# A change to a kernel

A Trainium2 kernel in Tile. Each change is traced through the code before it is run; then its result is given, and at the end why.

## The inputs

From the reference program:

~~~python
kernel_name = 'mk_adj_ffn_d2_adj_256_47e885'
~~~

The reference program's inputs, by name, type and shape:

~~~text
x: float32 [4096, 256]
adj: float32 [4096, 4096]
L0_gnn_gcn_w: float32 [256, 256]
L0_gnn_gcn_b: float32 [256]
L0_gnn_ln_g: float32 [256]
L0_gnn_ln_b: float32 [256]
L0_gnn_w_in: float32 [256, 1024]
L0_gnn_conv_w: float32 [512, 4]
L0_gnn_conv_b: float32 [512]
L0_gnn_w_xp: float32 [512, 48]
L0_gnn_w_dt: float32 [16, 512]
L0_gnn_b_dt: float32 [512]
L0_gnn_A_log: float32 [512, 16]
L0_gnn_D_skip: float32 [512]
L0_gnn_w_out: float32 [512, 256]
L0_ffn_gate_w: float32 [256, 8]
L0_ffn_gate_b: float32 [8]
L0_ffn_W1: float32 [8, 256, 512]
L0_ffn_b1: float32 [8, 512]
L0_ffn_W2: float32 [8, 512, 256]
L0_ffn_b2: float32 [8, 256]
L1_gnn_W_proj: float32 [256, 256]
L1_gnn_b_proj: float32 [256]
L1_gnn_W_gcn: float32 [256, 256]
L1_gnn_b_gcn: float32 [256]
L1_ffn_router_w1: float32 [256, 128]
L1_ffn_router_b1: float32 [128]
L1_ffn_router_w2: float32 [128, 6]
L1_ffn_router_b2: float32 [6]
L1_ffn_expert_w1: float32 [6, 256, 256]
L1_ffn_expert_b1: float32 [6, 256]
L1_ffn_expert_w2: float32 [6, 256, 256]
L1_ffn_expert_b2: float32 [6, 256]
L1_ffn_expert_w3: float32 [6, 256, 256]
L1_ffn_expert_b3: float32 [6, 256]
~~~

## The kernel

This version passes the check below. Parts that the changes do not touch are left out, as marked.

~~~python
from contextlib import ExitStack
import concourse.bass as bass
import concourse.tile as tile
from concourse import mybir
from concourse.bass import ds
from concourse.masks import make_identity, make_upper_triangular
from concourse._compat import with_exitstack
F32 = mybir.dt.float32
BF16 = mybir.dt.bfloat16
I32 = mybir.dt.int32
AF = mybir.ActivationFunctionType
ALU = mybir.AluOpType
AX = mybir.AxisListType
PSUM = bass.MemoryType.PSUM
DRAM = bass.MemoryType.DRAM
P = 128
CW = 512
TPC = CW // P
TR = 256
# ... lines 20 to 22 left out
def kernel_body(ctx: ExitStack, tc: tile.TileContext, out: bass.AP, **a):
    nc = tc.nc
    x, adj, adjT = a["x"], a["adj"], a["adjT"]
    N, D = x.shape
    DB = D // P
    NT = N // P
    NC = N // CW
    DI = a["L0_gnn_w_out"].shape[0]
    MB = DI // P
    NS = a["L0_gnn_A_log"].shape[2]
    R = a["L0_gnn_w_dt"].shape[0]
    KC = a["L0_gnn_conv_w"].shape[2]
    E0 = a["L0_ffn_gate_w"].shape[2]
    HB = a["L0_ffn_b1"].shape[2]
    E1 = a["L1_ffn_router_w2"].shape[1]
    def tokens(ap, c):
        return ap[c * CW:(c + 1) * CW, :].rearrange("(t p) d -> p t d", p=P)
    const = ctx.enter_context(tc.tile_pool(name="const", bufs=1))
    small = ctx.enter_context(tc.tile_pool(name="small", bufs=3))
    dram = ctx.enter_context(tc.tile_pool(name="dram", bufs=1, space=DRAM))
    ident = const.tile([P, P], F32, name="ident")
    make_identity(nc, ident)
    mhalf = const.tile([P, 8], F32, name="mhalf")
    nc.gpsimd.memset(mhalf, -0.5)
    cmax = const.tile([1, NC], F32, name="cmax")
    x1d = [dram.tile([CW, D], F32, name=f"x1d{c}") for c in range(NC)]
    def load(pool, src, name, eng=None):
        t = pool.tile(list(src.shape), F32, name=name)
        (eng or nc.sync).dma_start(t, src)
        return t
    def load_bcast(pool, vec, name):
        t = pool.tile([P, vec.shape[1]], F32, name=name)
        nc.sync.dma_start(t, vec.to_broadcast([P, vec.shape[1]]))
        return t
    def layernorm(src, dst):
        T = src.shape[1]
# ... lines 59 to 66 left out
        for t in range(T):
            nc.vector.tensor_scalar(
                dst[:, t, :], src[:, t, :], mv[:, t, 0:1], rs[:, t:t + 1],
                ALU.subtract, ALU.mult,
            )
    def transpose_chunk(psum, tag, src, evac):
        for k in range(DB):
            ps = psum.tile([P, CW], F32, name="ps_tr", tag=tag)
            for t in range(TPC):
                nc.tensor.transpose(ps[:, t * P:(t + 1) * P], src[:, t, k * P:(k + 1) * P], ident)
            evac(k, ps)
    def router(ps, bias_b, E, rev, renorm, oh, wv):
        T = ps.shape[1]
        lg = small.tile([P, T, E], F32, name="rt_lg")
        nc.vector.tensor_tensor(lg, ps, bias_b.unsqueeze(1).to_broadcast([P, T, E]), ALU.add)
# ... lines 82 to 85 left out
        nc.vector.tensor_reduce(col(0), lg, AX.X, ALU.max)
        nc.vector.tensor_tensor(lg, lg, col(0).to_broadcast(sh), ALU.subtract)
        nc.scalar.activation(lg, lg, AF.Exp)
        nc.vector.tensor_reduce(col(1), lg, AX.X, ALU.add)
        nc.vector.reciprocal(col(1), col(1))
        p = small.tile(sh, F32, name="rt_p")
        nc.vector.tensor_tensor(p, lg, col(1).to_broadcast(sh), ALU.mult)
        hots = [oh[:, :, 0, :], oh[:, :, 1, :]]
        q = p
        for i in range(2):
# ... lines 96 to 98 left out
            nc.vector.tensor_tensor(hots[i], hots[i], rev, ALU.mult)
            nc.vector.tensor_reduce(col(4), hots[i], AX.X, ALU.max)
            nc.vector.tensor_tensor(hots[i], rev, col(4).to_broadcast(sh), ALU.is_equal)
            if i == 0:
                q2 = small.tile(sh, F32, name="rt_q")
                nc.vector.scalar_tensor_tensor(q2, hots[0], -4.0, p, ALU.mult, ALU.add)
# ... lines 105 to 107 left out
        else:
            nc.vector.tensor_tensor(col(3), col(3), col(2), ALU.subtract)
# ... lines 110 to 112 left out
            nc.vector.tensor_tensor(wv[:, :, 1:2], col(4), wv[:, :, 0:1], ALU.mult)
# ... lines 114 to 118 left out
    def layer_T(psum, tag, xT, w, func, bias, dst, kb, mb):
        for m in range(mb):
# ... lines 121 to 125 left out
            nc.scalar.activation(dst[:, m, :], ps, func, bias=bias[:, m:m + 1])
# ... lines 127 to 132 left out
    class Dispatch:
        def __init__(self, pool, E, name, rb):
            self.E, self.pool, self.name, self.rb = E, pool, name, rb
            self.G = G = 2 * rb * TPC
            self.nb = nb = NC // rb
            self.K = 2 * N // TR + E - 1
            self.C = self.K * TR // P
            self.wv = pool.tile([P, NT, 2], F32, name=f"{name}_wv")
# ... lines 141 to 144 left out
            self.xd = dram.tile([N, D], F32, name=f"{name}_xd")
            self.ys = dram.tile([2 * N + self.K * TR, D], F32, name=f"{name}_ys")
# ... lines 147 to 156 left out
            for b in range(nb):
                for i in range(2):
                    for t in range(G // 2):
                        g = 2 * t + i
                        nc.gpsimd.memset(
                            self.group[:, b, g:g + 1], float(i * NT + b * (G // 2) + t)
# ... lines 163 to 167 left out
        def place(self, b, psum, tag, pool):
            E, G = self.E, self.G
# ... lines 170 to 180 left out
            at = small.tile([P, G + 1, E], F32, name="pl_at")
            pv = ps[:, :(G + 1) * E].rearrange("p (g e) -> p g e", e=E)
            nc.vector.tensor_tensor(at, pv, self.count.to_broadcast([P, G + 1, E]), ALU.add)
            nc.vector.tensor_copy(self.count, at[:, G:G + 1, :])
# ... lines 185 to 188 left out
            nc.vector.tensor_tensor(one, at[:, :G, :], oh[:, :G, :], ALU.mult)
# ... lines 190 to 201 left out
        def tables(self, psum, tp, biases):
# ... lines 203 to 211 left out
            nc.vector.tensor_tensor_scan(ct[:, 0, :], onesf[:, :E], nt, 0.0, ALU.mult, ALU.add)
            nc.vector.tensor_tensor(base[:, 0, :], ct[:, 0, :], nt, ALU.subtract)
            nc.vector.tensor_scalar(base, base, float(TR // P), None, ALU.mult)
# ... lines 215 to 228 left out
            nc.vector.tensor_tensor(ge[:, :, :E], ge[:, :, :E], ge[:, :, 1:], ALU.subtract)
            ps = psum.tile([P, CW], F32, name="ps_inv", tag="pl")
            for b in range(self.nb):
# ... lines 232 to 235 left out
                nc.vector.tensor_tensor(
                    one, self.oh[b][:, :G, :], base.to_broadcast([P, G, E]), ALU.mult
# ... lines 238 to 244 left out
                nc.vector.tensor_scalar(eq[:, 0], hot, part1, None, ALU.mult)
                nc.vector.tensor_tensor(
                    eq[:, 1], hot, self.group[:, b, :].unsqueeze(2).to_broadcast([P, G, C]),
                    ALU.mult,
# ... lines 249 to 260 left out
            nc.vector.tensor_scalar(grp, grp, NT - 1, None, ALU.bitwise_and)
            nc.vector.tensor_copy(tok, grp)
            nc.vector.scalar_tensor_tensor(tok, tok, float(P), inv[:, 0, :], ALU.mult, ALU.add)
# ... lines 264 to 266 left out
            for n, b in enumerate(biases):
                bk = self.pool.tile([P, b.shape[2], K], F32, name=f"{name}_b{n}")
                for m in range(b.shape[2]):
                    nc.vector.tensor_tensor(
                        tmp, ge[:, :, :E],
                        b[:, :, m].unsqueeze(1).to_broadcast([P, K, E]), ALU.mult,
# ... lines 273 to 275 left out
            nc.vector.scalar_tensor_tensor(
                tok, inv[:, 1, :], float(P), inv[:, 0, :], ALU.mult, ALU.add
# ... lines 278 to 280 left out
            nc.vector.tensor_scalar(inv[:, 1, :], iota[:, :C], float(P), part1, ALU.mult, ALU.add)
            nc.vector.tensor_scalar(inv[:, 1, :], inv[:, 1, :], float(2 * N), None, ALU.add)
            nc.vector.tensor_tensor(no, no, inv[:, 1, :], ALU.mult)
# ... lines 284 to 306 left out
        def expert(self, k):
            return nc.values_load(
                self.exps[0:1, k:k + 1], engines=[mybir.EngineType.SP],
                min_val=0, max_val=self.E - 1,
                skip_runtime_bounds_check_because="clamped to the last expert",
            )
    class Route:
# ... lines 314 to 318 left out
        def prepare(self, b):
            dp, E, T = self.dp, self.dp.E, self.dp.rb * TPC
            xn = self.pool.tile([P, T, D], F32, name="xn_r")
            layernorm(self.source[:, b * T:(b + 1) * T, :], xn)
            for i in range(dp.rb):
                xT = self.pool.tile([P, DB, CW], F32, name="xnT_r", tag="fm", bufs=self.fm)
                xi = xn[:, i * TPC:(i + 1) * TPC, :]
                nc.sync.dma_start(tokens(dp.xd, b * dp.rb + i), xi)
                transpose_chunk(
                    self.psum, self.tags[0], xi, lambda k, ps: nc.scalar.copy(xT[:, k, :], ps)
# ... lines 329 to 341 left out
        def choose(self, b):
            dp, E, T = self.dp, self.dp.E, self.dp.rb * TPC
            router(
                self.ps.pop(b)[:, :T * E].rearrange("p (t e) -> p t e", e=E), self.bias_b, E,
# ... lines 346 to 348 left out
    class Logits:
        def __init__(self, w, kb, hidden=None):
            self.w, self.kb, self.hidden = w, kb, hidden
        def __call__(self, xT):
            return xT if self.hidden is None else self.hidden(xT)
    def expert_tiles(dp, psum, pool, weights, bias_out, layers, kb_out, spare):
        ps_h, ps_o, ps_t = psum
        def finish(k, w, bk, hT):
            ps = ps_o.tile([P, 2, D], F32, name="ps_y")
            for j in range(2):
                for m in range(kb_out):
                    nc.tensor.matmul(
                        ps[:, j, :], hT[:, m, j * P:(j + 1) * P], w[:, m, :],
                        start=(m == 0), stop=(m == kb_out - 1),
                    )
            yk = pool.tile([P, 2, D], F32, name="yk", bufs=3)
            nc.vector.tensor_tensor(yk, ps, bk.unsqueeze(1).to_broadcast([P, 2, D]), ALU.add)
            dp.put(k, yk)
        def layer(w, xT, mb, func, bias, name):
            hT = pool.tile([P, mb, TR], F32, name=name)
            for mm in range(mb // 2):
                ps = ps_h.tile([P, 2, TR], F32, name="ps_h")
                for j in range(2):
                    m = 2 * mm + j
                    for d in range(DB):
                        nc.tensor.matmul(
                            ps[:, j, :], w[:, d, m * P:(m + 1) * P], xT[:, d, :],
                            start=(d == 0), stop=(d == DB - 1),
                        )
                    nc.scalar.activation(hT[:, m, :], ps[:, j, :], func, bias=bias[:, m])
            return hT
        def tile_of(k, prev):
            e = dp.expert(k)
            xk = pool.tile([P, 2, D], F32, name="xk", bufs=4)
            dp.fetch(k, xk)
            ws = []
            for n, (src, shape) in enumerate(weights):
                w = pool.tile(shape, F32, name=f"wk{n}", bufs=3)
                nc.sync.dma_start(w, src(e))
                ws.append(w)
            bk = pool.tile([P, D], F32, name="bk", bufs=3)
            nc.sync.dma_start(bk, bias_out[ds(e, 1), :].to_broadcast([P, D]))
            ps = ps_t.tile([P, DB, TR], F32, name="ps_xt")
            for d in range(DB):
                for j in range(2):
                    nc.tensor.transpose(
                        ps[:, d, j * P:(j + 1) * P], xk[:, j, d * P:(d + 1) * P], ident
                    )
            hT = pool.tile([P, DB, TR], F32, name="xkT")
            nc.vector.tensor_copy(hT, ps)
            for n, (mb, func, bias) in enumerate(layers):
                hT = layer(ws[n], hT, mb, func, bias[:, :, k:k + 1], f"hk{n}")
                if n == 0 and prev is not None:
                    finish(*prev)
            return k, ws[-1], bk, hT
        def run(first, last):
            prev = None
            for k in range(first, last):
# ... lines 407 to 411 left out
        tiles = nc.values_load(dp.tiles[0:1, 0:1], min_val=1, max_val=dp.K)
# ... lines 413 to 415 left out
    def combine(dp, pool, c, src, dst):
        yg = []
        for i in range(2):
            yg.append(pool.tile([P, TPC, D], F32, name="yg", bufs=3))
            ld = nc.sync.dma_start(yg[i], tokens(dp.ys, i * NC + c))
            for o in dp.sent[-4:]:
                after(ld, o)
        for t in range(TPC):
            s_ = c * TPC + t
            for i in range(2):
                nc.vector.scalar_tensor_tensor(
                    dst[:, s_, :], yg[i][:, t, :], dp.wv[:, s_, i:i + 1], (src, dst)[i][:, s_, :],
                    ALU.mult, ALU.add,
                )
    with ExitStack() as s1:
        wp = s1.enter_context(tc.tile_pool(name="w_gnn0", bufs=1))
        w1p = s1.enter_context(tc.tile_pool(name="work1", bufs=1))
        w2p = s1.enter_context(tc.tile_pool(name="work2", bufs=2))
        adp = s1.enter_context(tc.tile_pool(name="adj0", bufs=3))
        ps_pt = s1.enter_context(tc.tile_pool(name="ps_pt", bufs=1, space=PSUM))
        ps_y = s1.enter_context(tc.tile_pool(name="ps_y", bufs=2, space=PSUM))
        ps_a = s1.enter_context(tc.tile_pool(name="ps_a", bufs=2, space=PSUM))
        ps_m = s1.enter_context(tc.tile_pool(name="ps_m", bufs=3, space=PSUM))
        xl = wp.tile([P, NT, D], F32, name="xl")
        for c in range(NC):
            nc.sync.dma_start(xl[:, c * TPC:(c + 1) * TPC, :], tokens(x, c))
            sl = xl[:, c * TPC:(c + 1) * TPC, :]
            layernorm(sl, sl)
        gcn_w = load(wp, a["L0_gnn_gcn_w"], "gcn_w")
        gcn_b = load_bcast(wp, a["L0_gnn_gcn_b"], "gcn_b")
        ln_g = load(wp, a["L0_gnn_ln_g"], "ln_g")
        ln_b = load(wp, a["L0_gnn_ln_b"], "ln_b")
        w_in = load(wp, a["L0_gnn_w_in"], "w_in")
        conv_w = load(wp, a["L0_gnn_conv_w"], "conv_w")
        conv_b = load(wp, a["L0_gnn_conv_b"], "conv_b")
        w_xp = load(wp, a["L0_gnn_w_xp"], "w_xp")
        w_dt = load(wp, a["L0_gnn_w_dt"], "w_dt")
        b_dt = load(wp, a["L0_gnn_b_dt"], "b_dt")
        negA = load(wp, a["L0_gnn_A_log"], "negA")
        d_skip = load(wp, a["L0_gnn_D_skip"], "d_skip")
        w_out = wp.tile([P, MB, D], F32, name="w_out")
        nc.sync.dma_start(w_out, a["L0_gnn_w_out"].rearrange("(m p) d -> p m d", p=P))
        nc.scalar.activation(negA, negA, AF.Exp)
        nc.vector.tensor_scalar(negA, negA, -1.0, None, ALU.mult)
# ... lines 460 to 467 stand in the diff
        GS = NS // 2
# ... lines 469 to 479 stand in the diff
            for r0 in range(c * CW, c * CW + CW, HW):
                pt = ps_pt.tile([P, DB, HW], F32, name="pt")
                for j4 in range(NT // 4):
                    at = adp.tile([P, 4, HW], F32, name="at")
                    nc.sync.dma_start(
                        at,
                        adjT[j4 * 4 * P:(j4 + 1) * 4 * P, r0:r0 + HW].rearrange(
                            "(j p) i -> p j i", p=P
                        ),
                    )
                    for jj in range(4):
                        j = 4 * j4 + jj
                        for k in range(DB):
                            nc.tensor.matmul(
                                pt[:, k, :], xl[:, j, k * P:(k + 1) * P], at[:, jj, :],
                                start=(j == 0 and k == 0), stop=(j == NT - 1 and k == DB - 1),
                            )
                        yield
                pts = w1p.tile([P, DB, HW], F32, name="pts", bufs=2)
                nc.scalar.copy(pts, pt)
                halves.append(pts)
                yield
# ... lines 502 to 512 stand in the diff
            EARLY = {
# ... lines 514 to 519 stand in the diff
                self.h = w1p.tile([P, TPC, D], F32, name="h")
                self.st = small.tile([P, TPC, 6], F32, name="ln_st")
                self.mv = small.tile([P, TPC, 2], F32, name="ln_mv")
                self.rs = small.tile([P, TPC], F32, name="ln_rs")
                self.nm = small.tile([P, TPC], F32, name="ln_nm")
                self.ps, self.psy = {}, {}
            def at(self, i, plan=None):
                for name in (plan or self.PLAN).get(i, ()):
                    name, *arg = name.split()
                    getattr(self, "do_" + name)(*map(int, arg))
            def psum(self, key, shape=(P, CW)):
                self.ps[key] = ps_m.tile(list(shape), F32, name=f"ps_{key[0]}", tag="m")
                return self.ps[key]
            def do_gcn(self, hh):
                ps = self.psum(("gcn", hh), (P, 2, D))
                for j in range(2):
                    for k in range(DB):
                        nc.tensor.matmul(
                            ps[:, j, :], self.pts[hh][:, k, j * P:(j + 1) * P], gcn_w[:, k, :],
                            start=(k == 0), stop=(k == DB - 1),
                        )
            def do_biased(self, hh):
                hs = self.h[:, 2 * hh:2 * hh + 2, :]
                nc.vector.tensor_tensor(
                    hs, self.ps.pop(("gcn", hh)), gcn_b.unsqueeze(1).to_broadcast([P, 2, D]),
                    ALU.add,
                )
                nc.scalar.activation(hs, hs, AF.Relu)
# ... lines 548 to 554 left out
            def do_normal(self):
                nc.vector.scalar_tensor_tensor(
                    self.nm, self.mv[:, :, 0], -1.0, self.rs, ALU.mult, ALU.mult
                )
                for t in range(TPC):
                    nc.scalar.activation(
                        self.h[:, t, :], self.h[:, t, :], AF.Identity, bias=self.nm[:, t:t + 1],
                        scale=self.rs[:, t:t + 1],
                    )
            def do_turn(self, k):
                ps = self.psum(("turn", k))
                for t in range(TPC):
                    nc.tensor.transpose(
                        ps[:, t * P:(t + 1) * P], self.h[:, t, k * P:(k + 1) * P], ident
# ... lines 569 to 581 stand in the diff
                ps = self.psum(("xz", m))
                for k in range(DB):
                    nc.tensor.matmul(
                        ps, w_in[:, k, m * P:(m + 1) * P], self.hT[:, k, :],
# ... lines 586 to 612 stand in the diff
                ps = self.ps[("dbc", 0)]
                for m in range(half * H, half * H + H):
                    nc.tensor.matmul(
                        ps[:W, :], w_xp[:, m, :], self.us[:, m, :],
                        start=(m == 0), stop=(m == MB - 1),
                    )
            def do_scatter(self):
                self.dbc = w1p.tile([W, CW], F32, name="dbc")
                nc.scalar.copy(self.dbc, self.ps.pop(("dbc", 0))[:W, :])
                self.bcd = dram.tile([2 * NS, CW], F32, name=f"bcd{self.c}")
                nc.sync.dma_start(self.bcd, self.dbc[R:W, :])
            def do_dt(self, m):
                if m == 0:
# ... lines 626 to 632 stand in the diff
                )
            def do_abs(self, m):
                ps = self.ps.pop(("dt", m))
                a, b = divmod(m, H)
                nc.scalar.activation(self.du[a][:, b, :], ps, AF.Abs, bias=b_dt[:, m:m + 1])
                nc.scalar.activation(self.dt[a][:, b, :], ps, AF.Relu, bias=b_dt[:, m:m + 1])
            def do_exp(self):
                for a in range(2):
                    nc.scalar.activation(self.du[a], self.du[a], AF.Exp, scale=-1.0)
            def do_plus(self):
                for a in range(2):
# ... lines 644 to 661 stand in the diff
                        )
                if i == 3:
                    fronts[self.c] = self
        def keep_gated(c):
            yd = dram.tile([P, MB, CW], F32, name=f"yd{c}")
            nc.sync.dma_start(yd, fronts[c].us[:, :MB, :])
            return yd
        class Tail:
            def __init__(self, c, hh, kept=None):
                self.c, self.hh, self.kept = c, hh, kept
                self.xr = None
                self.todo = [lambda: self.product(0), lambda: self.product(1), self.put]
            @staticmethod
            def step(tails):
                if tails:
                    tails[0].todo.pop(0)()
                    if len(tails) > 1 and tails[1].xr is None:
                        tails[1].fetch()
                    if not tails[0].todo:
                        tails.pop(0)
            def fetch(self):
                self.xr = w2p.tile([P, 2, D], F32, name="xr")
                rows = tokens(x, self.c)[:, 2 * self.hh:2 * self.hh + 2, :]
                nc.sync.dma_start(self.xr, rows)
                if self.kept is None:
                    self.y = fronts[self.c].us[:, :MB, self.hh * HW:(self.hh + 1) * HW]
                else:
                    self.y = adp.tile([P, 4, HW], F32, name="at")
                    nc.sync.dma_start(self.y, self.kept[:, :, self.hh * HW:(self.hh + 1) * HW])
            def product(self, j):
                if self.xr is None:
                    self.fetch()
                if j == 0:
                    self.ps = ps_m.tile([P, 2, D], F32, name="ps_out", tag="m")
                for m in range(MB):
                    nc.tensor.matmul(
                        self.ps[:, j, :], self.y[:, m, j * P:(j + 1) * P], w_out[:, m, :],
                        start=(m == 0), stop=False,
                    )
                nc.tensor.matmul(self.ps[:, j, :], ident, self.xr[:, j, :], start=False, stop=True)
            def put(self):
                nc.scalar.copy(self.xr, self.ps)
                rows = tokens(x1d[self.c], 0)[:, 2 * self.hh:2 * self.hh + 2, :]
                nc.sync.dma_start(rows, self.xr)
        class Step:
            def __init__(self, c, i):
                self.c, self.i = c, i
                self.half, r = divmod(i, 2 * GS)
# ... lines 710 to 716 stand in the diff
                    self.cb = w2p.tile([P, 2, CW], F32, name="cb")
                    for t, r0 in ((self.bb, 2 * self.g), (self.cb, NS + 2 * self.g)):
                        nc.sync.dma_start(t, self.f.bcd[r0:r0 + 2, :].partition_broadcast(P))
                else:
                    self.bb, self.cb = prev.bb, prev.cb
                self.db = w2p.tile([P, 2, CW], F32, name="db")
                nc.gpsimd.tensor_tensor(
                    self.db, self.f.du[self.half][:, self.mi:self.mi + 1, :].to_broadcast([P, 2, CW]), self.bb,
                    ALU.mult,
                )
            def decay(self, j):
                n = 2 * self.g + j
                da = ps_a.tile([P, CW], F32, name="da")
                nc.scalar.activation(
                    da, self.f.dt[self.half][:, self.mi, :], AF.Exp, scale=negA[:, self.m, n:n + 1]
                )
                return da
            def scan(self, j, da):
                n = 2 * self.g + j
                nc.vector.tensor_tensor_scan(
                    self.db[:, j, :], da, self.db[:, j, :], state[:, self.m, n:n + 1],
                    ALU.mult, ALU.add,
                )
            def product(self):
# ... lines 741 to 787 stand in the diff
            prop = propagation(0)
            advance(NT + 1)
            fr = Front(0)
# ... lines 791 to 803 stand in the diff
                c, i = divmod(n, STEPS)
                if n == 0:
                    cur = Step(0, 0)
# ... lines 807 to 813 stand in the diff
                        tails.extend(Tail(c - 1, hh) for hh in range(2))
                if i == 8 and c == NC - 2:
                    tails.extend(Tail(k, hh, kept[k]) for k in range(c) for hh in range(2))
                if i == 8:
                    fr = Front(c + 1) if c + 1 < NC else None
                    prop = propagation(c + 2) if c + 2 < NC else iter(())
                if i == STEPS - 1 and fr is not None:
                    fr.at(i, Front.EARLY)
# ... lines 822 to 827 stand in the diff
                    if nxt is not None:
                        das.append(nxt.decay(j))
# ... lines 830 to 852 stand in the diff
    keep = ctx.enter_context(tc.tile_pool(name="keep", bufs=1))
    x2 = keep.tile([P, NT, D], F32, name="x2")
    gn = keep.tile([P, NT, D], F32, name="gn")
    b_gcn = load(keep, a["L1_gnn_b_gcn"], "b_gcn")
    b_gcn_b = load_bcast(keep, a["L1_gnn_b_gcn_row"], "b_gcn_b")
    onesf = keep.tile([P, P], F32, name="onesf")
    nc.gpsimd.memset(onesf, 1.0)
    ones = keep.tile([P, P], BF16, name="ones_b")
    nc.gpsimd.memset(ones, 1.0)
    tri = keep.tile([P, P], BF16, name="tri")
    make_upper_triangular(nc, tri, 1.0, diag=False)
    iota = keep.tile([P, P], F32, name="iota")
    nc.vector.tensor_tensor_scan(iota, onesf, onesf, -1.0, ALU.mult, ALU.add)
    part1 = keep.tile([P, 1], F32, name="part1")
    nc.vector.tensor_reduce(part1, tri, AX.X, ALU.add)
    nc.vector.tensor_scalar(part1, part1, -1.0, float(P), ALU.mult, ALU.add)
    wp = ctx.enter_context(tc.tile_pool(name="w_ffn0", bufs=1))
    with ExitStack() as s2:
        gate_w = load(wp, a["L0_ffn_gate_w"], "gate_w")
        gate_b = load_bcast(wp, a["L0_ffn_gate_b"], "gate_b")
        for c in range(NC):
            nc.sync.dma_start(x2[:, c * TPC:(c + 1) * TPC, :], tokens(x1d[c], 0))
        b1 = load(wp, a["L0_ffn_b1"], "b1")
        dp = Dispatch(wp, E0, "d0", 2)
        w_proj = load(wp, a["L1_gnn_W_proj"], "w_proj")
        b_proj = load(wp, a["L1_gnn_b_proj"], "b_proj")
        w_gcn = load(wp, a["L1_gnn_W_gcn"], "w_gcn")
        with ExitStack() as st:
            tp = st.enter_context(tc.tile_pool(name="tiles0", bufs=2))
            with ExitStack() as sr:
                rp = sr.enter_context(tc.tile_pool(name="route0", bufs=2))
                ps_r = sr.enter_context(tc.tile_pool(name="ps_r0", bufs=2, space=PSUM))
                rt = Route(
                    dp, ps_r, ("tr", "rt", "pl"), rp, rp, 2, x2, Logits(gate_w, DB), gate_b, False
# ... lines 887 to 893 left out
            expert_tiles(
                dp,
                [st.enter_context(tc.tile_pool(name=n, bufs=f, space=PSUM))
                 for n, f in (("ps_h0", 3), ("ps_o0", 2), ("ps_t0", 2))],
                tp,
                [
                    (lambda e: a["L0_ffn_W1"][ds(e, 1)].rearrange("o (k p) h -> p (o k) h", p=P),
                     [P, DB, HB * P]),
                    (lambda e: a["L0_ffn_W2"][ds(e, 1)].rearrange("o (k p) d -> p (o k) d", p=P),
                     [P, HB, D]),
# ... lines 904 to 906 left out
        keep1 = ctx.enter_context(tc.tile_pool(name="keep1", bufs=1))
        x3 = keep1.tile([P, NT, D], F32, name="x3")
# ... lines 909 to 915 left out
        def route1(pool, psum, tags, fm):
            def hidden(xT):
                rh = pool.tile([P, 1, CW], F32, name="rh", bufs=1)
                layer_T(psum, tags[0], xT, rw1, AF.Relu, rb1, rh, DB, 1)
# ... lines 920 to 923 left out
        adp = s2.enter_context(tc.tile_pool(name="adj1", bufs=4))
        wk = s2.enter_context(tc.tile_pool(name="work_g1", bufs=2))
        ps_f = s2.enter_context(tc.tile_pool(name="ps_f", bufs=2, space=PSUM))
        ps_m = s2.enter_context(tc.tile_pool(name="ps_m1", bufs=4, space=PSUM))
        def node_features(c):
            xn = wk.tile([P, TPC, D], F32, name="xn", tag="xn_r")
            layernorm(x2[:, c * TPC:(c + 1) * TPC, :], xn)
            xT = wk.tile([P, DB, CW], F32, name="xnT2", tag="fm", bufs=4)
            transpose_chunk(ps_m, "m", xn, lambda k, ps: nc.scalar.copy(xT[:, k, :], ps))
            h2 = wk.tile([P, DB, CW], F32, name="h2", tag="fm", bufs=4)
            layer_T(ps_m, "m", xT, w_proj, AF.Tanh, b_proj, h2, DB, DB)
            for hh in range(TPC // 2):
                ps = ps_m.tile([P, 2, D], F32, name="ps_gn", tag="m")
                for j in range(2):
                    t = 2 * hh + j
                    for k in range(DB):
                        nc.tensor.matmul(
                            ps[:, j, :], h2[:, k, t * P:(t + 1) * P], w_gcn[:, k, :],
                            start=(k == 0), stop=(k == DB - 1),
                        )
                t0 = c * TPC + 2 * hh
                nc.scalar.copy(gn[:, t0:t0 + 2, :], ps)
        def propagate1(c, before):
            pf = ps_f.tile([P, DB, CW], F32, name="pf")
            cnt = wk.tile([P, 2, CW], BF16, name="cnt", bufs=1)
            for j2 in range(NT // 2):
                before(j2)
                at = adp.tile([P, 2, CW], F32, name="at1")
                f = adp.tile([P, 2, CW], F32, name="f1")
                nc.sync.dma_start(
                    at,
# ... lines 955 to 958 left out
                nc.vector.tensor_scalar(f, at, 0.0, None, ALU.max)
                nc.scalar.activation(f, f, AF.Square)
                nc.scalar.activation(f, f, AF.Tanh)
                if j2 == 0:
                    nc.vector.tensor_scalar(cnt, at, 0.0, None, ALU.is_gt)
                else:
                    nc.vector.scalar_tensor_tensor(cnt, at, 0.0, cnt, ALU.is_gt, ALU.add)
                for jj in range(2):
                    j = 2 * j2 + jj
                    for k in range(DB):
                        nc.tensor.matmul(
                            pf[:, k, :], gn[:, j, k * P:(k + 1) * P], f[:, jj, :],
                            start=(j == 0), stop=(j == NT - 1),
                        )
            pc = ps_m.tile([P, CW], F32, name="pc", tag="m")
# ... lines 974 to 976 left out
            fT = wk.tile([P, DB, CW], F32, name="fT", tag="fm", bufs=4)
            for k in range(DB):
                nc.scalar.activation(fT[:, k, :], pf[:, k, :], AF.Relu, bias=b_gcn[:, k:k + 1])
            for hh in range(TPC // 2):
                ps = ps_m.tile([P, 2, D], F32, name="ps_ft", tag="m")
                for j in range(2):
                    t = 2 * hh + j
                    for k in range(DB):
                        nc.tensor.transpose(
                            ps[:, j, k * P:(k + 1) * P], fT[:, k, t * P:(t + 1) * P], ident
# ... lines 987 to 994 left out
        early = route1(wk, ps_m, ("m", "m", "m"), 4)
# ... lines 996 to 1002 left out
        for c in range(NC):
# ... lines 1004 to 1009 left out
    with ExitStack() as s3:
        gp = s3.enter_context(tc.tile_pool(name="topk", bufs=1))
        ps_t = s3.enter_context(tc.tile_pool(name="ps_t", bufs=2, space=PSUM))
        ps_m = s3.enter_context(tc.tile_pool(name="ps_m2", bufs=1, space=PSUM))
        with tc.If(many > TOPK):
            with tc.For_i(0, NT, 1) as i:
# ... lines 1016 to 1041 left out
                nc.vector.tensor_scalar(cnt, cnt, -1.0, float(TOPK), ALU.mult, ALU.add)
                nc.vector.tensor_scalar(eq, f, thf, None, ALU.is_equal)
                nc.vector.tensor_tensor_scan(pre, one, eq, 0.0, ALU.mult, ALU.add)
                nc.vector.scalar_tensor_tensor(eq, pre, cnt, eq, ALU.is_le, ALU.mult)
                nc.vector.scalar_tensor_tensor(eq, f, thf, eq, ALU.is_gt, ALU.add)
                nc.vector.tensor_tensor(f, f, eq, ALU.mult)
                pr = ps_m.tile([P, D], F32, name="ps_row")
                for j4 in range(NT // 4):
                    ps = ps_t.tile([P, 4, P], F32, name="ps_ta")
                    fT = gp.tile([P, 4, P], F32, name="fT_all", bufs=2)
                    for jj in range(4):
                        j = 4 * j4 + jj
                        nc.tensor.transpose(ps[:, jj, :], f[:, j * P:(j + 1) * P], ident)
                    nc.scalar.copy(fT, ps)
                    for jj in range(4):
                        j = 4 * j4 + jj
                        nc.tensor.matmul(
                            pr, fT[:, jj, :], gn[:, j, :], start=(j == 0), stop=(j == NT - 1)
                        )
                row = gp.tile([P, D], F32, name="row")
                xrow = gp.tile([P, D], F32, name="xrow")
# ... lines 1063 to 1069 left out
            for c in range(NC - 1):
                again.prepare(c)
                again.choose(c)
    with ExitStack() as s4:
        with ExitStack() as st:
            tp = st.enter_context(tc.tile_pool(name="tiles1", bufs=2))
            with ExitStack() as sr:
                rp = sr.enter_context(tc.tile_pool(name="route1", bufs=2))
                ps_r = sr.enter_context(tc.tile_pool(name="ps_r1", bufs=2, space=PSUM))
                rt = route1(rp, ps_r, ("tr", "rt", "pl"), 1)
                rt.prepare(NC - 1)
                rt.choose(NC - 1)
                b1k, b2k = dp1.tables(ps_r, rp, [eb1, eb2])
            expert_tiles(
                dp1,
                [st.enter_context(tc.tile_pool(name=n, bufs=f, space=PSUM))
                 for n, f in (("ps_h1", 3), ("ps_o1", 2), ("ps_t1", 2))],
                tp,
                [
                    (lambda e, i=i: a[f"L1_ffn_expert_w{i}"][:, ds(e, 1)].rearrange(
                        "p o k h -> p (o k) h"), [P, DB, D])
                    for i in (1, 2, 3)
                ],
                a["L1_ffn_expert_b3"], [(DB, AF.Relu, b1k), (DB, AF.Relu, b2k)], DB, False,
            )
        op = s4.enter_context(tc.tile_pool(name="out1", bufs=2))
        for c in range(NC):
            combine(dp1, op, c, x3, x3)
            nc.sync.dma_start(tokens(out, c), x3[:, c * TPC:(c + 1) * TPC, :])
def _lay_out(inputs):
    import numpy as np
    g = {k: np.asarray(v) for k, v in inputs.items()}
    def col(v):
        return v.reshape(-1, P).T
    def rows(w):
        return w.reshape(-1, P, w.shape[-1]).transpose(1, 0, 2)
    def cols3(b):
        return b.reshape(b.shape[0], -1, P).transpose(2, 0, 1)
    def rows4(w):
        return w.reshape(w.shape[0], -1, P, w.shape[-1]).transpose(2, 0, 1, 3)
    r = {"x": g["x"], "adj": g["adj"], "adjT": g["adj"].T}
    for n in ("gcn_w", "w_in", "w_xp", "conv_w", "A_log"):
        r["L0_gnn_" + n] = rows(g["L0_gnn_" + n])
    for n in ("ln_g", "ln_b", "conv_b", "b_dt", "D_skip"):
# ... lines 1114 to 1136 left out
    return {k: np.ascontiguousarray(v) for k, v in r.items()}
def kernel(**inputs):
# ... lines 1139 to 1143 left out
    for name, v in laid.items():
        arrays[f"in_{name}_dram"] = v
        args[name] = nc.dram_tensor(
            f"in_{name}_dram", v.shape, mybir.dt.from_np(v.dtype), kind="ExternalInput"
        ).ap()
    out = nc.dram_tensor("out_0_dram", laid["x"].shape, F32, kind="ExternalOutput").ap()
# ... lines 1150 to 1153 left out
~~~

## The check

Each version is built for the chip and then run in the instruction-level simulator with its race detector on. The run must end, and the outputs must be finite and agree with the reference within bounds. A version can fail by a data race, a semaphore race, a deadlock, NaN or inf, wrong values, a read of memory that it has not written, or a refusal by the build. The simulator fills memory that was never written with NaN and refuses most reads of bytes that still belong to an earlier tile. Tile gives a tile its slot at its first write; tiles of one tag take their slots in the order in which the code first writes them, while other ready work may be reordered; a deadlock over slots is found when the kernel is built.

## Change 1, to the kernel above

~~~diff
--- before.py
+++ after.py
@@ -460,8 +460,13 @@
         carry = wp.tile([P, MB, KC - 1], F32, name="carry")
         state = wp.tile([P, MB, NS], F32, name="state")
         dD = wp.tile([P, MB, P], F32, name="dD")
+        dK = wp.tile([P, MB, KC, P], F32, name="dK")
         for m in range(MB):
-            nc.vector.tensor_scalar(dD[:, m, :], ident, d_skip[:, m:m + 1], None, ALU.mult)
+            for k in range(KC):
+                nc.scalar.activation(
+                    dK[:, m, k, :], ident, AF.Identity, scale=conv_w[:, m, k:k + 1]
+                )
+            nc.scalar.activation(dD[:, m, :], ident, AF.Identity, scale=d_skip[:, m:m + 1])
         nc.gpsimd.memset(carry, 0.0)
         nc.gpsimd.memset(state, 0.0)
         H = MB // 2
@@ -469,11 +474,11 @@
         STEPS = H * 2 * GS
         W = R + 2 * NS
         HW = CW // 2
-        PE_RATIO = 1.1
-        FILL = {11: 8, 12: 2, 18: 3, 20: 2, 21: 6, 22: 1, 24: 40}
-        PIECE, PE_STEP, DVE_STEP = 1.0, 2.0, 4.2
-        PE_COST = {"gcn": 2, "turn": 0.8, "xz": 2, "project": 2, "dt": 1}
-        DVE_COST = {"biased": 0.8, "stats": 1.4, "conv": 2.6, "soft": 2.7}
+        PE_RATIO = 1.0
+        FILL = {11: 8, 12: 2, 17: 2, 19: 2, 21: 6, 22: 1, 24: 40}
+        PIECE, PE_STEP, DVE_STEP = 1.0, 1.1, 4.3
+        PE_COST = {"gcn": 4, "turn": 0.8, "xz": 2, "conv": 4, "project": 2, "dt": 1}
+        DVE_COST = {"biased": 0.8, "stats": 1.4, "soft": 2.7}
         psts, fronts = {}, {}
         def propagation(c):
             halves = psts[c] = []
@@ -502,11 +507,11 @@
         class Front:
             PLAN = {
                 8: ["gcn 0", "gcn 1"], 9: ["biased 0", "biased 1"], 11: ["normal"],
-                12: ["turn 0", "turn 1"], 13: ["turned 0", "turned 1", "xz 4", "xz 5"],
-                14: ["in 4", "in 5", "xz 6", "xz 7"], 15: ["in 6", "in 7", "xz 0", "xz 1"],
-                16: ["in 0", "in 1", "xz 2"], 17: ["conv 0", "in 2", "silu 2"],
-                18: ["conv 1", "xz 3"], 19: ["conv 2", "in 3", "silu 0"], 20: ["conv 3"],
-                21: ["silu 1", "project 0"], 22: ["project 1"],
+                12: ["turn 0", "turn 1"], 13: ["turned 0", "turned 1", "xz 0", "xz 1"],
+                14: ["in 0", "in 1", "xz 4"], 15: ["in 4", "conv 0", "xz 5"],
+                16: ["in 5", "conv 1", "xz 6"], 17: ["in 6", "silu 0", "xz 7"],
+                18: ["in 7", "in 2", "xz 3"], 19: ["in 3", "conv 2", "silu 2"],
+                20: ["conv 3", "project 0"], 21: ["silu 1"], 22: ["project 1"],
                 23: ["scatter", "dt 0", "dt 1", "dt 2"], 24: ["abs 0", "abs 1", "abs 2", "dt 3"],
                 25: ["abs 3", "exp"], 26: ["plus"], 27: ["log"],
             }
@@ -514,6 +519,7 @@
                 10: ["stats 0", "stats 1", "root"], 27: ["soft 0"], 29: ["soft 1"],
                 30: ["soft 2"], 31: ["soft 3"],
             }
+            LATE = {17: ["xz 2"]}
             def __init__(self, c):
                 self.c = c
                 self.pts = psts.pop(c)
@@ -569,13 +575,13 @@
                     )
             def do_turned(self, k):
                 if k == 0:
-                    self.hT = w1p.tile([P, DB, CW], F32, name="hT", tag="hl")
+                    self.hT = w1p.tile([P, DB, CW], F32, name="hT")
                 nc.scalar.activation(
                     self.hT[:, k, :], self.ps.pop(("turn", k)), AF.Identity,
                     bias=ln_b[:, k:k + 1], scale=ln_g[:, k:k + 1],
                 )
             def do_xz(self, m):
-                if m == MB:
+                if m == 0:
                     self.xc = w1p.tile([P, MB, KC - 1 + CW], F32, name="xc", tag="tmp")
                     self.us = w2p.tile([P, 2 * MB, CW], F32, name="us")
                     nc.scalar.copy(self.xc[:, :, :KC - 1], carry)
@@ -586,27 +592,28 @@
                         start=(k == 0), stop=(k == DB - 1),
                     )
             def do_in(self, m):
-                ps = self.ps[("xz", m)]
                 if m < MB:
-                    nc.scalar.copy(self.xc[:, m, KC - 1:], ps)
-                    nc.scalar.activation(
-                        ps, self.xc[:, m, :CW], AF.Identity,
-                        bias=conv_b[:, m:m + 1], scale=conv_w[:, m, 0:1],
-                    )
+                    nc.scalar.copy(self.xc[:, m, KC - 1:], self.ps[("xz", m)])
                     if m == MB - 1:
                         nc.scalar.copy(carry, self.xc[:, :, CW:])
                 else:
-                    nc.scalar.copy(self.us[:, m, :], ps)
+                    nc.scalar.copy(self.us[:, m, :], self.ps.pop(("xz", m)))
             def do_conv(self, m):
-                ps = self.ps.pop(("xz", m))
-                for k in range(1, KC):
-                    nc.vector.scalar_tensor_tensor(
-                        ps if k < KC - 1 else self.us[:, m, :], self.xc[:, m, k:k + CW],
-                        conv_w[:, m, k:k + 1], ps, ALU.mult, ALU.add,
+                for k in range(KC):
+                    nc.tensor.matmul(
+                        self.ps[("xz", m)], dK[:, m, k, :], self.xc[:, m, k:k + CW],
+                        start=(k == 0), stop=(k == KC - 1),
                     )
             def do_silu(self, i):
-                part = self.us[:, MB:, :] if i == 2 else self.us[:, i * H:i * H + H, :]
-                nc.scalar.activation(part, part, AF.Silu)
+                if i == 2:
+                    part = self.us[:, MB:, :]
+                    nc.scalar.activation(part, part, AF.Silu)
+                    return
+                for m in range(i * H, i * H + H):
+                    nc.scalar.activation(
+                        self.us[:, m, :], self.ps.pop(("xz", m)), AF.Silu,
+                        bias=conv_b[:, m:m + 1],
+                    )
             def do_project(self, half):
                 if half == 0:
                     self.psum(("dbc", 0))
@@ -626,7 +633,6 @@
                     self.dt = [w2p.tile([P, H, CW], F32, name="dt", bufs=3) for _ in range(2)]
                     self.du = [w2p.tile([P, H, CW], F32, name="du", bufs=3) for _ in range(2)]
                     self.t1 = w1p.tile([P, 2, H, CW], F32, name="t1", tag="tmp")
-                    self.lg = w1p.tile([P, 2, H, CW], F32, name="lg", tag="hl")
                 nc.tensor.matmul(
                     self.psum(("dt", m)), w_dt[:, m * P:(m + 1) * P], self.dbc[:R, :],
                     start=True, stop=True,
@@ -644,18 +650,18 @@
                     nc.scalar.activation(self.t1[:, a], self.du[a], AF.Identity, bias=1.0)
             def do_log(self):
                 for a in range(2):
-                    nc.scalar.activation(self.lg[:, a], self.du[a], AF.Ln, bias=1.0)
+                    nc.scalar.activation(self.du[a], self.du[a], AF.Ln, bias=1.0)
             def do_soft(self, i):
                 for a in range(2):
-                    t1, lg, dt, du = self.t1[:, a], self.lg[:, a], self.dt[a], self.du[a]
+                    t1, dt, du = self.t1[:, a], self.dt[a], self.du[a]
                     if i == 0:
                         nc.vector.scalar_tensor_tensor(
                             t1, t1, -1.0, du, ALU.add, ALU.subtract
                         )
                     elif i == 1:
-                        nc.vector.tensor_tensor(lg, lg, t1, ALU.subtract)
+                        nc.vector.tensor_tensor(du, du, t1, ALU.subtract)
                     elif i == 2:
-                        nc.vector.tensor_tensor(dt, dt, lg, ALU.add)
+                        nc.vector.tensor_tensor(dt, dt, du, ALU.add)
                     else:
                         nc.vector.tensor_tensor(
                             du, dt, self.us[:, a * H:a * H + H, :], ALU.mult
@@ -710,7 +716,7 @@
                 self.g, self.mi = divmod(r, 2)
                 self.m = 2 * self.half + self.mi
                 self.f = fronts[c]
-                self.diagonal = c >= NC - 2
+                self.paired = c * STEPS + i < NC * STEPS - 4
             def inputs(self, prev):
                 if self.mi == 0:
                     self.bb = w2p.tile([P, 2, CW], F32, name="bb")
@@ -741,47 +747,46 @@
                 nc.scalar.copy(
                     state[:, self.m, 2 * self.g:2 * self.g + 2], self.db[:, :, CW - 1]
                 )
-                self.hc = w2p.tile([P, 2, CW], F32, name="hc", bufs=6)
+                self.hc = w2p.tile([P, 2, CW], F32, name="hc", bufs=5)
                 nc.vector.tensor_tensor(self.hc, self.db, self.cb, ALU.mult)
+            def pair(self):
+                if self.paired:
+                    nc.gpsimd.dma_start(
+                        self.hc[:, 0, :], self.hc[:, 1, :], accum_op=ALU.add
+                    )
             def total(self):
                 f, m = self.f, self.m
                 if self.g == 0:
                     f.psy[m] = ps_y.tile([P, CW], F32, name="psy")
-                    if self.diagonal:
-                        nc.tensor.matmul(
-                            f.psy[m], dD[:, m, :], f.us[:, m, :], start=True, stop=False
-                        )
-                for j in range(2):
-                    n = 2 * self.g + j
+                    nc.tensor.matmul(
+                        f.psy[m], dD[:, m, :], f.us[:, m, :], start=True, stop=False
+                    )
+                last = 0 if self.paired else 1
+                for j in range(last + 1):
                     nc.tensor.matmul(
                         f.psy[m], ident, self.hc[:, j, :],
-                        start=(n == 0 and not self.diagonal), stop=(n == NS - 1),
+                        start=False, stop=(self.g == GS - 1 and j == last),
                     )
             def gate(self):
                 f, m = self.f, self.m
                 if self.g == GS - 1:
-                    ps, u = f.psy.pop(m), f.us[:, m, :]
-                    if not self.diagonal:
-                        nc.vector.scalar_tensor_tensor(
-                            ps, u, d_skip[:, m:m + 1], ps, ALU.mult, ALU.add
-                        )
-                    nc.vector.tensor_tensor(u, ps, f.us[:, MB + m, :], ALU.mult)
+                    u = f.us[:, m, :]
+                    nc.vector.tensor_tensor(u, f.psy.pop(m), f.us[:, MB + m, :], ALU.mult)
         with tc.manual_schedule(engines={
             mybir.EngineType.PE, mybir.EngineType.DVE, mybir.EngineType.Activation,
             mybir.EngineType.Pool,
         }):
             pe, dve = [PE_STEP] * STEPS, [DVE_STEP] * STEPS
-            for i, names in [*Front.PLAN.items(), *Front.EARLY.items()]:
+            for i, names in [*Front.PLAN.items(), *Front.EARLY.items(), *Front.LATE.items()]:
                 for name in names:
                     pe[i] += PE_COST.get(name.split()[0], 0.0)
                     dve[i] += DVE_COST.get(name.split()[0], 0.0)
             pieces = [0] * STEPS
-            for region in (range(8, 23), [*range(24, STEPS), *range(6)]):
-                for _ in range(NT):
-                    i = min(region, key=lambda i: pe[i] - PE_RATIO * dve[i])
-                    pieces[i] += 1
-                    pe[i] += PIECE
-            late = sum(pieces[:6])
+            for _ in range(2 * NT + 2):
+                i = min(range(STEPS), key=lambda i: pe[i] - PE_RATIO * dve[i])
+                pieces[i] += 1
+                pe[i] += PIECE
+            late = sum(pieces[:8])
             def advance(k=1):
                 for _ in range(k):
                     next(prop, None)
@@ -791,13 +796,14 @@
             fr.do_gcn(0)
             advance(NT + 1)
             fr.do_gcn(1)
-            prop, left = propagation(1), 2 * NT + 1 - late
+            prop, left = propagation(1), 2 * NT + 2 - late
             for i in range(9, STEPS):
                 fr.at(i, Front.EARLY)
                 fr.at(i)
                 k = min(FILL.get(i, 0), left)
                 advance(k)
                 left -= k
+                fr.at(i, Front.LATE)
             advance(left)
             steps, tails, kept = [], [], {}
             for n in range(NC * STEPS):
@@ -807,7 +813,7 @@
                     cur.inputs(None)
                     das = [cur.decay(0), cur.decay(1)]
                 steps.append(cur)
-                if i == 3 and c > 0:
+                if i == 5 and c > 0:
                     if c < NC - 1:
                         kept[c - 1] = keep_gated(c - 1)
                     else:
@@ -822,6 +828,8 @@
                 nxt = Step(*divmod(n + 1, STEPS)) if n + 1 < NC * STEPS else None
                 if nxt is not None:
                     nxt.inputs(cur)
+                if n > 0:
+                    steps[n - 1].pair()
                 old, das = das, []
                 for j in range(2):
                     cur.scan(j, old[j])
@@ -830,23 +838,22 @@
                 if 7 < i < STEPS - 1 and fr is not None:
                     fr.at(i, Front.EARLY)
                 cur.product()
+                if n > 3:
+                    steps[n - 4].gate()
                 if n > 2:
-                    steps[n - 3].gate()
-                if n > 1:
-                    steps[n - 2].total()
-                if i in (7, 23):
-                    advance()
+                    steps[n - 3].total()
                 if i > 7 and fr is not None:
                     fr.at(i)
                 Tail.step(tails)
                 advance(pieces[i])
+                if fr is not None:
+                    fr.at(i, Front.LATE)
                 cur = nxt
             n = NC * STEPS
-            steps[n - 3].gate()
-            steps[n - 2].total()
-            steps[n - 1].total()
-            steps[n - 2].gate()
-            steps[n - 1].gate()
+            for k in range(n - 3, n):
+                steps[k].total()
+            for k in range(n - 4, n):
+                steps[k].gate()
             tails.extend(Tail(NC - 1, hh) for hh in range(2))
             while tails:
                 Tail.step(tails)
~~~

### Trace

1. The hunks in order:
- Setup: adds `dK` `[P, MB, KC, P]` in `wp`; `dD` moves to ScalarE.
- Constants: new `FILL`, costs and ratios.
- `PLAN`: order becomes xz 0, 1, 4, 5, 6, 7, 2, 3; `LATE = {17: ["xz 2"]}` is added. This touches tag "m" of `ps_m`, 3 slots.
- `do_turned`: `hT` loses tag "hl". `do_xz`: `xc` and `us` are allocated at m == 0.
- `do_in`/`do_conv`/`do_silu`: the convolution becomes four matmuls back into the `("xz", m)` tile, which `do_silu` reads.
- `lg` is removed; `do_log` and `do_soft` use `du`.
- `Step`: `diagonal` becomes `paired`; `hc` goes from 6 to 5 bufs; `pair` is an accumulating DMA; `total`/`gate` change.
- Pieces are spread over all steps; `late` covers 8 steps.
- Loop: tails at i == 5, `pair` of n-1, `total` of n-3, `gate` of n-4, `LATE` after the pieces.

2. Shapes. `x` is `[4096, 256]`, which gives D = 256 and DB = 2. Plan keys up to 31 with `STEPS = H * 2 * GS` and xz 0..7 (`2 * MB` columns) give MB = 4, H = 2, GS = 8, STEPS = 32. "conv" shifts use KC. `bitwise_and` with `NT - 1` needs NT, hence NC, to be a power of two. The `kept` dictionary is filled only when `0 < c < NC - 1`, and its use at `c == NC - 2` is a loop over `range(c)`; with a power of two this path means NC of 4 or more.

3. Space. For KC = 4, `dK` adds 4·4·128·4 = 8192 bytes. The `hl` slot shrinks from `lg`'s 2·2·512·4 = 8192 to `hT`'s 4096, and `hc` loses one 4096-byte buffer. The net is 0 bytes. PSUM keeps 1+2+2+3 = 8 banks.

4. Are the convolution bytes right? `in m` copies the xz tile to `xc[:, m, KC-1:]`; `conv m` then starts with k == 0 and overwrites. A diagonal of `conv_w[:, m, k]` times `xc[:, m, k:k+CW]` summed over k gives the same sum, and `silu` adds `conv_b` as bias. `carry` is copied at "in 3" (19), after in 0, 1 (14) and in 2 (18), so all four tails of `xc` are written. `xc` is last read by conv 3 at 20, before `t1` takes tag "tmp" at 26. Closed.

5. Is `soft` right? t1 = (t1 - 1) - e, with du = Ln(1 + e) at 27. `do_log` overwrites `du`, and "soft 0" at key 27 of `EARLY` reads `du` as e. In the loop `fr.at(i, EARLY)` at 27 runs before `fr.at(i)`, so soft 0 reads e before `log` writes. In the prologue the order is the same. Then du = log - t1, dt += du, du = dt·u. Closed.

6. Pair. `hc[:, 0] += hc[:, 1]` is an accumulating DMA on the gpsimd queue, the path that the Trainium skill ties accumulation to. Source and destination are disjoint halves. Pair of n-1 is coded at n, total of n-1 at n+2, so Tile sees write then read. The last four steps are unpaired and sum j = 0, 1; `stop` falls on `last`. The `dD` matmul always starts the group. `hc` at n needs the slot of n-5, whose total was coded at n-2. Closed.

7. Pieces. `propagation` yields NT+1 times per half, 2·NT+2 in all; the pieces total 2·NT+2, and the part before i == 8 is `late`. The new front at i == 8 pops finished halves. Closed.

8. Tag "m", front alone. At 13: xz0, xz1. At 14: xz4 makes three. At 15: in 4 frees one, xz5 takes it. At 16: the same with xz6. At 17: in 6 frees one, silu 0 frees xz0 and xz1, xz7 and xz2 enter. At 20: xz2, xz3, dbc are three. At 23: dt 0..2 are three. The front alone fits exactly, and xz0 and xz1 now stay live from 13 to 17.

9. Does anything else use tag "m" at that time? `Tail.product(0)` does: `self.ps = ps_m.tile([P, 2, D], F32, name="ps_out", tag="m")`. At c = NC-2, i == 8, the kept tails are queued, 2·(NC-2) of them, four for NC = 4, while `fr = Front(c + 1)` runs. `Tail.step(tails)` comes after `fr.at(i)`, one todo per step: tail 0 at 8, 9, 10; tail 1 at 11, 12, 13; tail 2 at 14, 15, 16.

10. Slots at c = NC-2. At 8: gcn 0, gcn 1, out: three. At 12: turn 0, turn 1, out 1: three. At 13: the turned copies free two, xz0 and xz1 enter; `put` frees out 1. At 14: xz4 is third, then product(0) of tail 2 needs a fourth. It waits for xz4's release by "in 4", coded at 15 on ScalarE, whose own input precedes product(0) on TensorE. That alone can resolve, barring a `pts` copy among the pieces.

11. At 15 the TensorE order is conv 0, xz 5, then from `Tail.step` product(1). When xz 5 wants a slot, the holders are xz0, xz1 and out 2. Out 2 is released after `put`, `nc.scalar.copy(self.xr, self.ps)`, which needs product(1), later than xz 5 on TensorE. xz1 is released after silu 0, which needs conv 1 at 16, also later. xz0 needs only conv 0 on TensorE, but its silu is coded at 17 on ScalarE, behind "in 5" at 16, which reads the very tile xz 5 must write. All three releases lie behind xz 5.

12. Could the order be changed to escape? The block is `tc.manual_schedule` with PE, DVE, Activation and Pool listed, so these four keep code order. The older plan as a control: at 16, xz 2 was the fourth tile, but the waiting `put` needed only product(1) from 15, already ahead of it on TensorE. At 15, xz 0 and xz 1 had the slots of xz6 and xz7 plus out. That plan had no cycle; the new one closes one.

13. Weighing: arithmetic, space, accumulation and piece counts close. The slot cycle over `ps_m` at c = NC-2, i = 15 does not depend on timing; it depends on NC being at least 4, which the kept-tail code supports. The forecast is a deadlock over slots, found at build.

Verdict before the run: it deadlocks (chance of passing: 10 in 100).

### Result

The version deadlocked.

~~~text
DeadlockException: Deadlock detected!
Tile at_6146 (needed by I-6147, InstDMACopy from kernel.py::696) is waiting for a slot of tag 'at' (without tag= or offset=, a tile's tag is its name) of pool 'adj0' (bufs=3); all of that tag's slots are held by at_5885, at_5972, at_6058.
Tile xr_6056 (needed by I-6057, InstDMACopy from kernel.py::691) is waiting for a slot of tag 'xr' (without tag= or offset=, a tile's tag is its name) of pool 'work2' (bufs=2); all of that tag's slots are held by xr_5883, xr_5970.
Tile bb_6148 (needed by I-6150, InstDMACopy from kernel.py::725) is waiting for a slot of tag 'bb' (without tag= or offset=, a tile's tag is its name) of pool 'work2' (bufs=2); all of that tag's slots are held by bb_6027, bb_6087.
Tile db_6063 (needed by I-6064, InstTensorTensor from kernel.py::729) is waiting for a slot of tag 'db' (without tag= or offset=, a tile's tag is its name) of pool 'work2' (bufs=2); all of that tag's slots are held by db_6004, db_6031.
Tile cb_6149 (needed by I-6151, InstDMACopy from kernel.py::725) is waiting for a slot of tag 'cb' (without tag= or offset=, a tile's tag is its name) of pool 'work2' (bufs=2); all of that tag's slots are held by cb_6028, cb_6088.
Tile ps_xz_5996 (needed by I-5997, InstMatmult from kernel.py::590) is waiting for a slot of tag 'm' of pool 'ps_m' (bufs=3); all of that tag's slots are held by ps_out_5964, ps_xz_5938, ps_xz_5941.
If the tiles on a line above must be live at the same time, raise bufs= for their tag or give some of them another tag.
  line 1157, in kernel: with tile.TileContext(nc) as tc:
~~~

## Trying a fix

Step 11 found it: `ps_xz_5996` is xz 5, and the three holders of tag 'm' are `ps_out_5964` (out 2), `ps_xz_5938` and `ps_xz_5941`. The tails need a PSUM slot outside 'm'; the `pt` bank, idle once `propagation` has ended, supplies it.

~~~diff
--- before.py
+++ after.py
@@ -699,5 +699,5 @@
                     self.fetch()
                 if j == 0:
-                    self.ps = ps_m.tile([P, 2, D], F32, name="ps_out", tag="m")
+                    self.ps = ps_pt.tile([P, 2, D], F32, name="ps_out", tag="pt")
                 for m in range(MB):
                     nc.tensor.matmul(
~~~

The front alone never needs more than three slots of tag "m" in code order. Tails start at i == 8 of c = NC-2, when the last `propagation` has finished, and each `put` is coded before the next `product(0)`, so one `pt` slot suffices. Its size stays one bank, so PSUM stays at 8. The risk is a second fault behind the first, such as the accumulating DMA; the trace's counts make this less likely. Chance of passing: 84 in 100.

The patched version passed the check.

The run confirms that with `ps_out` in the `pt` bank the slots suffice and nothing else fails the check; the patched version was not run on a chip. The patch cures the fault and keeps the whole change. It gives up a choice of slots: a tail's `product(0)` now waits for the previous `put`. That the tails "need a PSUM slot outside 'm'" is too strong: by step 8's counts, starting no new tail while the convolution's tiles are live would be another place to mend, though it was not run.

## Why change 1 failed

A tile's first write waits until a slot of its tag is free, and under `tc.manual_schedule` nothing behind it on that engine can overtake it if the engine is listed. So some slot must come free through work that depends, by data or by engine order, neither on that write nor on anything behind it on its engine; the release itself may be coded later on another engine. The message's list of holders, read with the coding order, shows where this breaks. Before the change, xz 6 and xz 7 were drained before xz 0 and xz 1 were written, and the fourth tile, xz 2, waited only for a `put` whose `product(1)` was already ahead on TensorE.

On a chip. The build stops while the instructions are being ordered, so no program exists and nothing reaches a chip.

The trace in hindsight. Steps 9 to 11 decided it, and they hold.

Open points: step 13 rested on NC of at least 4; `x` is `[4096, 256]` and CW is 512, so NC = 8. Tail 2 is the stuck one and each kept tail fetches into `at` once, so the holders `at_5885`, `at_5972`, `at_6058` are those of tails 2, 3 and 4, and `at_6146` is that of tail 5. That means at least six tails, hence NC of at least 5, and 8 or more with step 2's power of two. Step 10's reservation about a `pts` copy closes, as c + 2 = NC gives `iter(())`; the same fact leaves the `pt` bank free for the patched version. Step 12's reading of `tc.manual_schedule` was inferred, and the stop agrees with it. Step 3's KC = 4 is the last dim of `L0_gnn_conv_w`, `[512, 4]`. The trace named no second fault, and the run of the patched version showed none.

To carry over. When a change lengthens the life of tiles under a shared tag in a manually ordered kernel, list the holders at each new allocation, including other users of the tag such as the tails, and check that at least one holder can be released without the waiting instruction, without anything behind it on its engine if that engine is listed, and without anything that depends on these by data or by engine order.
